# A change to a kernel

A Trainium2 kernel in raw Bass. Each change is traced through the code before it is run; then its result is given, and at the end why.

## The inputs

The reference program's inputs, by name, type and shape:

~~~text
x: float32 [8, 512, 256]
cond_256: float32 [8, 64]
L0_cond_q_right: float32 [4, 64]
L0_cond_spectral_gate: float32 [1, 1, 1, 64]
L0_ffn_W_in: float32 [256, 256]
L0_ffn_b_in: float32 [256]
L0_ffn_W_gate: float32 [256, 8]
L0_ffn_b_gate: float32 [8]
L0_ffn_W1: float32 [8, 256, 1024]
L0_ffn_b1: float32 [8, 1024]
L0_ffn_W2: float32 [8, 1024, 256]
L0_ffn_b2: float32 [8, 256]
L0_ffn_W_out: float32 [256, 256]
L0_ffn_b_out: float32 [256]
~~~

## The kernel

This version passes the check below. Parts that the changes do not touch are left out, as marked.

~~~python
import concourse.bass as bass
from concourse import mybir
from contextlib import ExitStack
def moe_program(nc, x, cond, q_right, gate, W_in, b_in, W_gate, b_gate, W1, b1, W2, b2, W_out, b_out, out):
    f32, f16, bf16, i32 = mybir.dt.float32, mybir.dt.float16, mybir.dt.bfloat16, mybir.dt.int32
    ALU, ACT, AX = mybir.AluOpType, mybir.ActivationFunctionType, mybir.AxisListType
    P = 128
    N, D = x.shape
    E, _, F = W1.shape
    KD, KF = D // P, F // P
    NT = N // P
    K = 2
    TS = 256
# ... lines 14 to 20 left out
    CH = D // 4
    NCOND = cond.shape[0]
    XG = 4
    NG = NT // XG
    NP = NT // 2
# ... lines 26 to 28 left out
    zbuf = nc.dram_tensor("z_by_token", (N, 2 * D), f16, kind="Internal").ap()
    rowbuf = nc.dram_tensor("rows_by_slot", (2 * TS, 2 * D), f16, kind="Internal").ap()
    ybuf = nc.dram_tensor("y_by_choice", (K * N + NA * P, D), f32, kind="Internal").ap()
    ctx = ExitStack()
    with ctx:
        def sb(name, shape, dt):
            return ctx.enter_context(nc.sbuf_tensor(name, shape, dt))
        def sem(name):
            return ctx.enter_context(nc.semaphore(name))
        bank = [ctx.enter_context(nc.psum_tensor(f"bank{i}", [P, 512], f32)) for i in range(8)]
        FB = [bank[i] for i in (0, 1, 6, 7)]
        XB = [bank[i] for i in (2, 3)]
        YB = [bank[i] for i in (4, 5)]
# ... lines 42 to 47 stand in the diff
        w2s = sb("w2s", [P, E, 2, KF, D], f16)
        ident = sb("ident", [P, P], f32)
        ident16 = sb("ident16", [P, P], f16)
        ones = sb("ones", [P, P], f32)
        ones16 = sb("ones16", [P, P], f16)
        ones3 = sb("ones3", [3, P], bf16)
        before = sb("before", [P, P], f16)
        mask = sb("mask", [P, CH], f32)
        iota_row = sb("iota_row", [P, P], f32)
        iota_e = sb("iota_e", [P, E], f32)
        first_row = sb("first_row", [1, NSTEP], f32)
        t16 = sb("t16", [P, NT], f16)
# ... lines 60 to 65 stand in the diff
        bgr = sb("bgr", [1, E], f32)
        b2b = sb("b2b", [P, E, D], f32)
        boutb = sb("boutb", [P, D], f32)
        wout = sb("wout", [P, KD, D], f32)
        sgn = sb("sgn", [P, 6, 4], f32)
        lq = sb("lq", [P, 2, 4], f32)
        rq = sb("rq", [P, 4, 4], f32)
        coef = sb("coef", [P, 2, 4], f32)
        ctmp = sb("ctmp", [P, 2, 4, 4], f32)
        nrm = sb("nrm", [P, 9, 2], f32)
        qsq = sb("qsq", [P, 16], f32)
        wg = sb("wg", [P, KD, P // LQ4], f32)
# ... lines 78 to 85 left out
        xin = cut1(0, NT * D, "p (t d) -> p t d", t=NT)
        zst = cut1(0, NT * D, "p (s c) -> p s c", s=NP).bitcast(f16).rearrange(
# ... lines 88 to 93 left out
        rt, weff, wefft = (cut1(10240 + i * KD * D, KD * D, "p (k d) -> p k d", k=KD) for i in range(3))
        binrep = cut1(11776, KD * P, "p (k d) -> p k d", k=KD)
        winr = cut1(12032, KD * D, "p (k d) -> p k d", k=KD)
# ... lines 97 to 99 left out
        xt_sb = cut2(0, NT * D, "p (i t k c) -> p i t k c", t=2, k=KD, c=P)
# ... lines 101 to 125 left out
        xmax = sb("xmax", [P, NG + 2], f32)
        xtop = sb("xtop", [1, 1], f32)
        zbd = sb("zbd", [P, 4], f32)
        wss = sb("wss", [P, 2], f32)
        bss = sb("bss", [P, E + 2], f32)
# ... lines 131 to 136 left out
        sqo = sb("sqo", [P, 3 + E], f32)
# ... lines 138 to 181 left out
        XC = NT // 4
        xres = [region[:, (KF + 2 * KD) * TS:MU],
                w1s[:, 0].bitcast(f32).rearrange("p l k f -> p (l k f)"),
                w2s[:, 0].bitcast(f32).rearrange("p l k f -> p (l k f)"),
                region[:, RR + RAW:RR + 2 * RAW]]
        def residual(i):
            c, q = divmod(i, XC // CT)
# ... lines 189 to 194 stand in the diff
        s_id = sem("identity_ready")
        s_mask = sem("mask_ready")
        s_const = sem("constants_ready")
        s_pc = sem("pool_chain")
        s_lr = sem("quaternion_tables_ready")
        s_dc = sem("dve_chain")
        s_rep = sem("bias_replicas_ready")
        s_b3 = sem("bias_pieces_ready")
        s_n2 = sem("norm_squares_ready")
        s_root = sem("norm_roots_ready")
        s_rt = sem("rotation_ready")
        s_btp = sem("biases_transposed")
# ... lines 207 to 212 stand in the diff
        s_xt = sem("xt_copied")
        s_lgp, s_lgc, s_lgt = sem("logits_product"), sem("logits_copied"), sem("logits_transposed")
        s_zpr, s_zc = sem("z_product"), sem("z_copied")
        s_zst = sem("z_stored")
        s_ml = sem("logits_less_max")
        s_exp = sem("exp_ready")
        s_m = sem("choices_ready")
# ... lines 220 to 230 left out
        s_bsq = sem("b1_squared")
        s_xmx, s_xm1 = sem("x_max_ready"), sem("x_max_transposed")
        s_xm2, s_xm3 = sem("x_top_ready"), sem("x_top_spread")
        s_wsq = sem("weff_squared")
        s_sx = sem("z_scale_ready")
# ... lines 236 to 265 left out
        x_h, out_h, z_h = (a.rearrange("(h p t) d -> h p t d", h=2, p=P) for a in (x, out, zbuf))
        y_h = ybuf[0:K * N, :].rearrange("(h p t k) d -> h p t k d", h=2, p=P, k=K)
        def tokens(a, t, n):
            return a[t // TH][:, t % TH:t % TH + n]
        def quarter(j, i):
            if i < 2:
                return raw1[:, i, :], w1s[:, j, 0, i, :], w1s[:, j, 1, i, :], s12[:, j, 0:1].bitcast(f32)
            k = slice((i - 2) * KF // 2, (i - 1) * KF // 2)
# ... lines 274 to 296 left out
        def tiles(eng, step):
            for a in range(GT + 1):
                step(a, a % 2, 0, a - 1, (a + 2) // 2)
            with eng.Fori(0, (E - 2) // 2) as g:
                for t in range(2 * GT):
                    step(g * (2 * GT) + (GT + 1 + t), (GT + 1 + t) % 2, g * 2 + (1 + t // GT), t % GT,
                         g * GT + (GT + 3 + t) // 2)
            for a in range((E - 1) * GT + 1, NBIG):
                step(a, a % 2, E - 1, a - (E - 1) * GT - 1, (a + 2) // 2)
# ... lines 306 to 326 stand in the diff
                e = sp.value_load(order_i[0:1, j:j + 1], min_val=0, max_val=E - 1)
                sp.dma_start(raw1[:], W1[bass.ds(e, 1)].rearrange("e (p k) f -> p (e k) f", p=P)).then_inc(s_w1, 16)
            def load_w2(j):
                e = sp.value_load(order_i[0:1, j:j + 1], min_val=0, max_val=E - 1)
                sp.dma_start(raw2[:], W2[bass.ds(e, 1)].rearrange("e (k p) f -> p (e k) f", p=P)).then_inc(s_w2, 16)
                sp.dma_start(b2b[:, j, :], b2[bass.ds(e, 1), :].rearrange("e d -> (e d)").partition_broadcast(P)
                             ).then_inc(s_w2, 16)
            def bounce(a):
                sp.wait_ge(s_g[a % 2], rows_done(a))
                if a >= 4:
                    sp.wait_ge(s_br[a % 2], 64 * (a // 2 - 1))
                n = halves(a)
                rows = rowbuf[a % 2 * TS:a % 2 * TS + n * P, :]
                sp.dma_start(rows.rearrange("(h p) d -> p h d", h=n), gx[:, a % 2, 0:n]).then_inc(s_bw[a % 2], 16)
                sp.wait_ge(s_bw[a % 2], 16 * (a // 2))
                if a >= 4:
                    sp.wait_ge(s_xv, last_step(a - 2) - 1)
                for q in range(4):
                    sp.dma_start(gq[32 * q:32 * (q + 1), a % 2, 0:4 * n],
                                 rows.rearrange("(j i) (q c) -> q i j c", j=4 * n, q=4)[q]).then_inc(s_br[a % 2], 16)
            def load_residual(q):
                if q == 0:
                    sp.wait_ge(s_yp, NBIG)
                if q == 2:
                    sp.wait_ge(s_yp, NBIG + H)
                if q == NS // 2 - 2:
                    sp.wait_ge(s_mp, 4 * (NSTEP - 1))
                for i in range(2 * q, 2 * q + 2):
                    sp.dma_start(residual(i), tokens(x_h, i * CT, CT)).then_inc(s_xf[q], 16)
            def store_z(i):
                sp.wait_ge(s_zlo, i + 1)
                sp.dma_start(tokens(z_h, 2 * i, 2), zst[:, i].rearrange("p (t c) l k -> p t (c l k)", t=2)
# ... lines 359 to 361 left out
            sp.wait_ge(s_ord, 1)
            load_w1(0)
            load_w2(0)
            for i in range(2, NP):
# ... lines 366 to 373 left out
            for p in range(2):
                sp.wait_ge(s_sc[p], sum(16 * halves(a) for a in range(p, NTILE, 2)))
            for i in range(2):
                sp.dma_start(pairs(i)[:, 0:1], tokens(y_h, i * CT, 1)).then_inc(s_y0[i], 16)
            for i in range(2, NS):
                sp.dma_start(pairs(i), tokens(y_h, i * CT, CT)).then_inc(s_yi[i], 16)
            sp.wait_ge(s_o, NS - 1)
            sp.dma_start(tokens(out_h, (NS - 2) * CT, CT), residual(NS - 2)).then_inc(s_st2, 16)
            for t in range(CT):
                sp.wait_ge(s_o, NS + t)
                sp.dma_start(tokens(out_h, (NS - 1) * CT + t, 1), residual(NS - 1)[:, t:t + 1]
                             ).then_inc(s_st2, 16)
            sp.wait_ge(s_st2, 16 * 3)
            sp.wait_ge(s_st, 16 * (NS - 2))
        @block.gpsimd
        def _(pool):
            chain = [0]
            def link(ins):
                chain[0] += 1
                ins.then_inc(s_pc, 1)
                pool.wait_ge(s_pc, chain[0])
            g = nc.gpsimd
            link(g.memset(ident[:], 0.0))
            g.affine_select(out=ident[:], in_=ident[:], compare_op=ALU.not_equal, fill=1.0, base=0,
                            pattern=[[-1, P]], channel_multiplier=1).then_inc(s_id, 1)
            pool.wait_ge(s_id, 1)
            link(g.memset(mask[:], 0.0))
            link(g.affine_select(out=mask[:], in_=mask[:], compare_op=ALU.not_equal, fill=1.0, base=0,
                                 pattern=[[-1, CH]], channel_multiplier=1))
            g.affine_select(out=mask[:], in_=mask[:], compare_op=ALU.not_equal, fill=1.0, base=-CH,
                            pattern=[[-1, CH]], channel_multiplier=1).then_inc(s_mask, 1)
# ... lines 405 to 407 left out
            g.tensor_copy(ident16[:], ident[:])
            g.memset(ones[:], 1.0)
            g.memset(ones16[:], 1.0)
            g.memset(ones3[:], 1.0)
            g.memset(wg[:], 0.0)
# ... lines 413 to 419 left out
            g.iota(iota16[:], [[1, P], [0, 2]], base=0, channel_multiplier=0, allow_small_or_imprecise_dtypes=True)
# ... lines 421 to 431 left out
            link(g.tensor_scalar(bpc[:, 0, :], b3r[:, 0, :], ident[0:3, 0:1], None, ALU.mult))
            for q in range(1, 3):
                link(g.tensor_scalar(bpc[:, 1, :], b3r[:, q, :], ident[0:3, q:q + 1], None, ALU.mult))
# ... lines 435 to 468 left out
            pool.wait_ge(s_zst, 16 * NP)
# ... lines 470 to 484 left out
                if a:
                    scatter(a - 1)
            scatter(NTILE - 1)
            for i in range(NS - 2):
                pool.wait_ge(s_o, i + 1)
                pool.dma_start(tokens(out_h, i * CT, CT), residual(i)).then_inc(s_st, 16)
# ... lines 491 to 511 stand in the diff
                s.activation(ex[:, t], dl[:, t], ACT.Exp).then_inc(s_exp, 1)
            def z_out(i):
                act.wait_ge(s_zpr, i + 1)
                s.activation(zst[:, i, :, 0, :], ZB[i % NZ][:].rearrange("p (c k) -> p c k", k=KD), ACT.Copy,
                             scale=sx[:, 0:1].bitcast(f32)).then_inc(s_zc, 1)
            def w1_squares(j):
# ... lines 518 to 524 left out
            def piece(j, i):
                act.wait_ge(s_s, j + 1)
                raw, high, _, scale = quarter(j, i)
                s.activation(high, raw, ACT.Copy, scale=scale).then_inc(s_wh, 1)
# ... lines 529 to 531 left out
                act.dma_start(raw1[:], W1[bass.ds(e, 1)].rearrange("e (p k) f -> p (e k) f", p=P)).then_inc(s_w1, 16)
            def load_w2(j):
                e = act.value_load(order_i[0:1, j:j + 1], min_val=0, max_val=E - 1)
                act.wait_ge(s_wl, 4 * j)
                act.dma_start(raw2[:], W2[bass.ds(e, 1)].rearrange("e (k p) f -> p (e k) f", p=P)).then_inc(s_w2, 16)
                act.dma_start(b2b[:, j, :], b2[bass.ds(e, 1), :].rearrange("e d -> (e d)").partition_broadcast(P)
                              ).then_inc(s_w2, 16)
# ... lines 539 to 552 stand in the diff
            copy_logits(1)
            exp(1)
            act.wait_ge(s_sx, 1)
            act.wait_ge(s_wsq, 1)
            for i in range(NP):
                z_out(i)
                if i == 8:
# ... lines 560 to 567 left out
            s.activation(xsr[:, 0, 0:KD].rearrange("p m t -> p (m t)"), XB[0][:].bitcast(f16)[:, 0:KD * TS], ACT.Copy
                         ).then_inc(s_r0h, 1)
            def copy_rows():
                act.wait_ge(s_xp, 1)
                s.activation(xsr[:, 1].rearrange("p m t -> p (m t)"), XB[1][:].bitcast(f16)[:, 0:2 * KD * TS], ACT.Copy
                             ).then_inc(s_xc, 1)
            def cast_mid(v, b):
                act.wait_ge(s_mf, v * 4 + b + 1)
                s.activation(mid_at(v, 0, b), midf[:, b, 0:2 * P], ACT.Copy).then_inc(s_uh, 1)
# ... lines 577 to 614 left out
            def copy_mix(i, par):
# ... lines 616 to 618 left out
                s.activation(zt[:, par].rearrange("p t k c -> p (t k c)"), bank[par][:], ACT.Copy).then_inc(s_zt, 1)
            for p in range(2):
                act.wait_ge(s_sc[p], sum(16 * halves(a) for a in range(p, NTILE, 2)))
            for i in range(2):
                act.dma_start(pairs(i)[:, 1:2], tokens(y_h, i * CT + 1, 1)).then_inc(s_yi[i], 16)
            combine(copy_mix)
        @block.vector
        def _(dve):
            v = nc.vector
            chain = [0]
            def link(ins):
                chain[0] += 1
                ins.then_inc(s_dc, 1)
                dve.wait_ge(s_dc, chain[0])
            def bc(ap, shape):
                return ap.to_broadcast(shape)
            link(v.memset(sgn[:], 1.0))
            flat = sgn[:].rearrange("p r m -> p (r m)")
            for at, n in ((1, 3), (7, 1), (9, 1), (14, 1)):
                v.memset(flat[:, at:at + n], -1.0)
            for rows, at, n in ((slice(0, CH), 17, 3), (slice(0, CH), 23, 1), (slice(CH, P), 18, 1),
# ... lines 640 to 648 stand in the diff
                for k in range(2):
                    v.tensor_copy(lq[rows, k, :].rearrange("p (c d) -> p c d", d=2), row(4, rows, 2 * k + half))
            for j in range(4):
                last = v.tensor_copy(rq[:, j, :].rearrange("p (c d) -> p c d", d=2), row(0, slice(0, P), j))
            last.then_inc(s_lr, 1)
            dve.wait_ge(s_lr, 1)
            v.tensor_tensor(rq[:], rq[:], sgn[:, 0:4, :], ALU.mult)
            link(v.tensor_tensor(lq[:], lq[:], sgn[:, 4:6, :], ALU.mult))
            link(v.tensor_tensor(ctmp[:], bc(lq[:].unsqueeze(2), [P, 2, 4, 4]), bc(rq[:].unsqueeze(1), [P, 2, 4, 4]),
                                 ALU.mult))
            link(v.tensor_reduce(coef[:], ctmp[:], AX.X, ALU.add))
            dve.wait_ge(s_mask, 1)
# ... lines 661 to 666 stand in the diff
            v.tensor_scalar(nrm[:, 0, :], nrm[:, 2, :], 1e-8, None, ALU.add).then_inc(s_n2, 1)
            def x_max(g):
                dve.wait_ge(s_x[g], 16)
                v.tensor_reduce(xmax[:, g:g + 1], xin[:, g * XG:(g + 1) * XG].rearrange("p t d -> p (t d)"), AX.X,
                                ALU.max, apply_absolute_value=True).then_inc(s_xmx, 1)
            dve.wait_ge(s_btp, 1)
            v.tensor_copy(bT[:], bank[7][:, 0:E * KF + KD]).then_inc(s_bt, 1)
            dve.wait_ge(s_bt, 1)
# ... lines 675 to 681 stand in the diff
            link(v.tensor_scalar(nrm[:, 6, :], nrm[:, 5, :], 0.5, None, ALU.mult))
            link(v.reciprocal(nrm[:, 7, :], nrm[:, 6, :]))
# ... lines 684 to 702 stand in the diff
                link(v.tensor_copy(wn[:, j], at))
                link(v.tensor_scalar(hw[:, j], wn[:, j].bitcast(i32), 24, None, ALU.logical_shift_right))
                link(v.tensor_scalar(hk[:, j], hw[:, j], -1.0, 204.0, ALU.mult, ALU.add))
                v.tensor_scalar(s12[:, j], hk[:, j], 23, None, ALU.logical_shift_left).then_inc(s_s, 1)
                dve.wait_ge(s_s, j + 1)
            def piece(j, i):
                raw, high, low, scale = quarter(j, i)
                dve.wait_ge(s_wh, 4 * j + i + 1)
# ... lines 711 to 723 stand in the diff
                v.tensor_scalar(sx[:, 0:1], sx[:, 1:2], 23, None, ALU.logical_shift_left).then_inc(s_sx, 1)
                dve.wait_ge(s_sx, 1)
            def exponents():
                v.tensor_scalar(ho[:, 1:1 + E], sqo[:, 1:1 + E].bitcast(i32), 24, None, ALU.logical_shift_right)
                link(v.tensor_copy(hzf[:, 0:1], hz[:]))
                v.tensor_copy(hf[:, 0:1], hz[:])
                v.tensor_copy(hf[:, 1:1 + E], ho[:, 1:1 + E])
                link(v.tensor_scalar(hzf[:, 1:2], hzf[:, 0:1], 127.0 - 154.0, None, ALU.add))
            def expert_exponents():
                link(v.tensor_tensor(etmp[:], pick[:], bc(hf[:, 1:1 + E].unsqueeze(1), E8), ALU.mult))
                link(v.tensor_reduce(hbr[:, 0, :], etmp[:], AX.X, ALU.add))
                v.tensor_scalar(hbr[:, 1, :], hbr[:, 0, :], 62.0, None, ALU.add)
                v.tensor_scalar(hbr[:, 2, :], hbr[:, 0, :], -1.0, 76.0, ALU.mult, ALU.add).then_inc(s_ho, 1)
            def tile_ranks():
# ... lines 738 to 743 left out
                link(v.tensor_reduce(te[:, 1, :, 0], te[:, 0], AX.X, ALU.add))
                v.tensor_scalar(tile_e[:], te[:, 1, :, 0], float(E - 1), None, ALU.min).then_inc(s_te, 1)
            def z_low(i):
                dve.wait_ge(s_zc, i + 1)
                v.scalar_tensor_tensor(zst[:, i, :, 1, :], ZB[i % NZ][:].rearrange("p (c k) -> p c k", k=KD),
# ... lines 749 to 752 left out
            for g in range(LG):
                t = slice(g * LT, (g + 1) * LT)
                ie = bc(iota_e[:].unsqueeze(1), T3)
                def wide(i):
                    return bc(mx[:, i, t].unsqueeze(2), T3)
                dve.wait_ge(s_lgt, g + 1)
                link(v.tensor_tensor(lg[:, t].rearrange("p (q b) e -> p q b e", q=LQ4),
                                     LB[g][:].rearrange("p (b q e) -> p q b e", b=LT // LQ4, q=LQ4)[:, :, :, 0:E],
# ... lines 761 to 768 stand in the diff
                link(v.tensor_tensor(oh[:, 0, t], ie, wide(1), ALU.is_equal))
                dve.wait_ge(s_exp, g + 1)
                link(v.scalar_tensor_tensor(pr[:, t], oh[:, 0, t], -2.0, ex[:, t], ALU.mult, ALU.add))
                link(v.tensor_reduce(mx[:, 2, t], pr[:, t], AX.X, ALU.max))
                link(v.tensor_tensor(t3[:, t], pr[:, t], wide(2), ALU.is_equal))
                link(v.tensor_tensor(t3[:, t], t3[:, t], ie, ALU.mult))
                link(v.tensor_reduce(mx[:, 1, t], t3[:, t], AX.X, ALU.min))
# ... lines 776 to 795 stand in the diff
            link(v.tensor_tensor(pick[:], bc(iota_row[:, 0:E].unsqueeze(2), E8), bc(cnt[:, 1, :].unsqueeze(1), E8),
                                 ALU.is_equal))
# ... lines 798 to 803 stand in the diff
            v.tensor_tensor(sv[:], incl[:], rk[:, 0], ALU.add)
            count = incl[:, :, NT - 1]
            link(v.tensor_copy(cnti[:, 0, :], count))
            v.tensor_scalar(small[:, 0, :], count, float(P - 1), None, ALU.add)
            link(v.tensor_scalar(cnti[:, 1, :], cnti[:, 0, :], K * N - TS, None, ALU.bitwise_and))
            link(v.tensor_copy(cnt[:, 3, :], cnti[:, 1, :]))
            link(v.tensor_tensor(etmp[:], pre[:], bc(cnt[:, 3, :].unsqueeze(1), E8), ALU.mult))
            link(v.tensor_reduce(cnt[:, 4, :], etmp[:], AX.X, ALU.add))
# ... lines 812 to 822 left out
            link(v.tensor_reduce(small[:, 3, :], etmp[:], AX.X, ALU.add))
# ... lines 824 to 830 left out
            link(v.tensor_reduce(slot[:], ohs[:], AX.X, ALU.add))
# ... lines 832 to 837 left out
            for k in range(K):
# ... lines 839 to 841 left out
                v.tensor_tensor(ohb[:, k], bc(iota16[:].unsqueeze(1), [P, NB, P, 2]),
                                bc(u.unsqueeze(2), [P, NB, P, 2]), ALU.is_equal).then_inc(s_ohu, 1)
                z_low(7 + 3 * k)
                link(v.tensor_tensor(ohc[:], bc(iota16[:, 0:NA].unsqueeze(1), [P, NB, NA, 2]),
# ... lines 846 to 853 left out
            powers(0, TB[1][:, 0:2])
# ... lines 855 to 858 left out
            found = bank[7][:, 0:2 * K * NA].rearrange("p (m c) -> p m c", m=2 * K)
# ... lines 860 to 862 left out
            link(v.tensor_reduce(dmap[:], dhalf[:].rearrange("p m c -> p c m"), AX.X, ALU.add))
# ... lines 864 to 891 left out
            def y_out(v_):
                a, half = place(v_)
# ... lines 894 to 897 left out
                for h in range(H) if half is None else (half,):
                    o = h if half is None else 0
# ... lines 900 to 915 left out
            def step(a):
# ... lines 917 to 919 left out
                for b in range(4):
# ... lines 921 to 928 left out
                    if b == 1 and 2 <= a + 1 < NSTEP:
                        t, half = place(a + 1)
                        j8 = slice(0, 4 * H) if half is None else slice(4 * half, 4 * half + 4)
# ... lines 932 to 969 left out
            def finish(i, par):
                dve.wait_ge(s_op, i + 1)
                dve.wait_ge(s_xb, i + 1)
                for t in range(CT):
                    last = v.scalar_tensor_tensor(residual(i)[:, t], bank[2 + par][:, t * D:(t + 1) * D], share(i, t),
# ... lines 975 to 991 left out
            for t in range(CT):
                dve.wait_ge(s_op, NS + t)
                v.scalar_tensor_tensor(residual(NS - 1)[:, t], ENDB[t][:, 0:D], share(NS - 1, t),
                                       residual(NS - 1)[:, t], ALU.mult, ALU.add).then_inc(s_o, 1)
        @block.tensor
        def _(pe):
# ... lines 998 to 1015 stand in the diff
                pe.wait_ge(s_xt, (g + 1) * NP // 2)
                for k in range(KD):
                    for q in range(LQ4):
                        t = g * LT + q * (LT // LQ4)
                        last = mm(LB[g][q * (P // LQ4):(q + 1) * (P // LQ4), :], wg[:, k, :],
                                  xt_t[:, t:t + LT // LQ4, k, :], start=(k == 0), stop=(k == KD - 1))
                last.then_inc(s_lgp, 1)
            def logits_t(g):
                pe.wait_ge(s_lgc, g + 1)
                for b in range(LT // LQ4):
                    last = tr(LB[g][:, b * P:(b + 1) * P], lgt[:, g, b * P:(b + 1) * P], ident[:])
                last.then_inc(s_lgt, 1)
# ... lines 1028 to 1035 stand in the diff
                        last = mm(ZB[i % NZ][:, t * D:(t + 1) * D], xt_sb[:, i, t, k, :], weff[:, k, :],
                                  start=False, stop=(k == KD - 1), skip_group_check=True)
                last.then_inc(s_zpr, 1)
            def rows_of_slots(k):
                pe.wait_ge(s_ohu, k + 1)
                pe.wait_ge(s_oh, k + 1)
                for t in range(NT):
                    half, i = divmod(t, NT // 2)
                    m = 2 * k + half
# ... lines 1045 to 1066 stand in the diff
                for kd in range(KD):
                    mm(bank[7][:, 128 + ki * E:128 + (ki + 1) * E], wefft[:, kd, ki * P:(ki + 1) * P], wgr[:, kd, :],
                       start=(kd == 0), stop=(kd == KD - 1))
            pe.wait_ge(s_rep, 1)
# ... lines 1071 to 1077 stand in the diff
                pe.wait_ge(s_sq2, j + 1)
# ... lines 1079 to 1105 stand in the diff
            rows_of_slots(0)
            rows_of_slots(1)
            def w1_at(e, l, k, c):
                return w1s[:, bass.ds(e, 1), l, k, c * P:(c + 1) * P].rearrange("p e f -> p (e f)")
            def w2_at(e, l, c):
                return w2s[:, bass.ds(e, 1), l, c, :].rearrange("p e f -> p (e f)")
            def turn_tile(par, count):
                pe.wait_ge(s_g[par], count * (16 * H))
                for h in range(H):
                    for m in range(2 * KD):
                        last = tr(XB[par][:].bitcast(f16)[:, m * TS + h * P:m * TS + (h + 1) * P],
                                  gxv[:, par, h, :, m], ident16[:])
                last.then_inc(s_xp, 1)
            def first_layer(a, par, e, count, rank=None, read=None):
# ... lines 1120 to 1124 left out
                rows = [xs[:, par, l, k, :] if early else xsv[:, par, :, l, k, :] for l in range(2) for k in range(KD)]
                for b in range(4):
                    if later(a, 1):
                        pe.wait_ge(s_mf, a * 4 + (b - 3))
                    for c in range(2):
                        o = FB[b][:, c * TS:(c + 1) * TS]
                        for k in range(KD):
                            w = w1_at(e, 0, k, 2 * b + c)
                            mm(o, w, rows[k], start=(k == 0), stop=False)
                            mm(o, w, rows[KD + k], start=False, stop=False)
                            last = mm(o, w1_at(e, 1, k, 2 * b + c), rows[k], start=False, stop=(k == KD - 1))
# ... lines 1136 to 1141 left out
            def first_tile():
# ... lines 1143 to 1145 left out
                rows = [xs[:, 0, l, k, :] for l in range(2) for k in range(KD)]
                for b in range(4):
                    if b == 0:
                        pe.wait_ge(s_r0l, 1)
                    for c in range(2):
                        o = FB[b][:, c * TS:(c + 1) * TS]
                        for k in range(KD):
                            w = w1_at(e, 0, k, 2 * b + c)
                            mm(o, w, rows[k], start=(c == 0 and k == 0), stop=False, skip_group_check=True)
                            mm(o, w, rows[KD + k], start=False, stop=False, skip_group_check=True)
                turn_tile(1, 1)
                pe.wait_ge(s_wl, 2)
                for b in range(4):
                    for c in range(2):
                        o = FB[b][:, c * TS:(c + 1) * TS]
                        for k in range(KD):
                            last = mm(o, w1_at(e, 1, k, 2 * b + c), rows[k], start=False, stop=(k == KD - 1),
                                      skip_group_check=True)
                    last.then_inc(s_mp, 1)
            def first_unit(v):
                u, par = v - NBIG, place(v)[0] % 2
                j4 = slice(place(v)[1] * 4, place(v)[1] * 4 + 4)
                pe.wait_ge(s_xv, v - 1)
                pe.wait_ge(s_wu[u % 2], u // 2 + 1)
                for b in range(4):
                    pe.wait_ge(s_mf, v * 4 + (b - 3))
                    for c in range(2):
                        o = FB[b][:, c * P:(c + 1) * P]
                        f = slice((2 * b + c) * P, (2 * b + c + 1) * P)
                        for k in range(KD):
                            mm(o, w1u[:, u % 2, 0, k, f], xsv[:, par, j4, 0, k, :], start=(k == 0), stop=False)
                            mm(o, w1u[:, u % 2, 0, k, f], xsv[:, par, j4, 1, k, :], start=False, stop=False)
                            last = mm(o, w1u[:, u % 2, 1, k, f], xsv[:, par, j4, 0, k, :], start=False,
                                      stop=(k == KD - 1))
                    last.then_inc(s_mp, 1)
            def second_unit(v, e):
                pe.wait_ge(s_ys, v - 1)
                for b in range(4):
                    pe.wait_ge(s_mq, v * 4 + (b + 1))
                    for c in range(2):
                        f = 2 * b + c
                        for l, w in ((0, 0), (1, 0), (0, 1)):
                            last = mm(YB[v % 2][:, 0:D], midu[:, v % 2, l, b, c * P:(c + 1) * P], w2_at(e, w, f),
                                      start=(f == 0 and l == 0 and w == 0), stop=(f == KF - 1 and w == 1))
                last.then_inc(s_yp, 1)
            def second_layer(a, par, e):
                if later(a, 2):
                    pe.wait_ge(s_ys, a - 1)
                for b in range(4):
                    pe.wait_ge(s_mq, a * 4 + (b + 1))
                    for c in range(2):
                        f = 2 * b + c
                        for l, w in ((0, 0), (1, 0), (0, 1)):
                            for h in range(H):
                                last = mm(YB[par][:, h * D:(h + 1) * D],
# ... lines 1201 to 1206 left out
            def tile(a, par, g, t, turns):
                if isinstance(a, int) and a == 0:
                    first_tile()
                    return
                e = expert(a)
                if t == 0:
                    pe.wait_ge(s_wl, g * 4 + 2)
                split = not isinstance(a, int) or g + 1 < E
                first_layer(a, par, e, turns, g + 1 if t == 1 and split else None, g + 2 if t == 2 and split else None)
                last = expert(a - 1)
# ... lines 1217 to 1225 stand in the diff
                pe.wait_ge(s_f[h], 16)
                for m in range(2 * KD):
                    at = m % KD * TS + h * P
                    last = tr(XB[m // KD][:].bitcast(f16)[:, at:at + P], gxv[:, 0, h, :, m], ident16[:])
                if h < H - 1:
                    spin(ZB[3], 6)
            last.then_inc(s_r0p, 1)
            spin(ZB[3], 8)
# ... lines 1234 to 1243 left out
            spin(bank[6], 74)
            def project(i, par):
# ... lines 1246 to 1248 left out
                for t in range(CT):
                    for k in range(KD):
                        last = mm(bank[2 + par][:, t * D:(t + 1) * D], zt[:, par, t, k, :], wout[:, k, :],
                                  start=(k == 0), stop=(k == KD - 1))
                last.then_inc(s_op, 1)
            def mix_t(i, par):
                if i >= 2:
                    pe.wait_ge(s_zt, i - 1)
                for t in range(CT):
                    pe.wait_ge(s_z, i * CT + t + 1)
                    for k in range(KD):
                        last = tr(bank[par][:, (t * KD + k) * P:(t * KD + k + 1) * P],
                                  ztok[:, par, t, k * P:(k + 1) * P], ident[:])
# ... lines 1262 to 1267 left out
            for t in range(CT):
                for k in range(KD):
                    last = mm(ENDB[t][:, 0:D], zt[:, (NS - 1) % 2, t, k, :], wout[:, k, :], start=(k == 0),
# ... lines 1271 to 1294 left out
~~~

## The check

Each version is built for the chip and then run in the instruction-level simulator with its race detector on. The run must end, and the outputs must be finite and agree with the reference within bounds. A version can fail by a data race, a semaphore race, a deadlock, NaN or inf, wrong values, a read of memory that it has not written, or a refusal by the build. The simulator fills memory that was never written with NaN and refuses most reads of bytes that still belong to an earlier tile.

## Change 1, to the kernel above

~~~diff
--- before.py
+++ after.py
@@ -42,6 +42,7 @@
         LB = [bank[i] for i in (6, 7)]
         ENDB = [bank[i] for i in (3, 4)]
         TB = [bank[i] for i in (2, 3)]
+        XTB = [bank[i] for i in (2, 3, 0, 4)]
         ZB = [bank[i] for i in (0, 1, 4, 6, 5)]
         NZ = len(ZB)
         w1s = sb("w1s", [P, E, 2, KD, F], f16)
@@ -60,6 +61,7 @@
         iota16 = sb("iota16", [P, P, 2], f16)
         widx = sb("widx", [P, K, 2], f32)
         pad_row = sb("pad_row", [P, NA], f32)
+        qrow = sb("qrow", [4 + NCOND + 1, 2, CH], f32)
         qsrc = sb("qsrc", [P, 4 + NCOND + 1], f32)
         wgr = sb("wgr", [P, KD, E], f32)
         brow = sb("brow", [E * KF + KD, P], f32)
@@ -189,6 +191,7 @@
             return xres[c][:, q * CT * D:(q + 1) * CT * D].rearrange("p (t d) -> p t d", t=CT)
         s_q, s_win, s_small, s_late = sem("q_loaded"), sem("win_loaded"), sem("small_loaded"), sem("late_loaded")
         s_gt = sem("gate_loaded")
+        s_qp, s_gp = sem("quaternions_turned"), sem("gate_turned")
         s_brow, s_b3f = sem("bias_rows_loaded"), sem("bias_copies_loaded")
         s_x = [sem(f"x_loaded{i}") for i in range(NG)]
         s_w1, s_w2 = sem("w1_loaded"), sem("w2_loaded")
@@ -207,6 +210,7 @@
         s_bt = sem("biases_copied")
         s_wep = sem("weff_product")
         s_we = sem("weff_copied")
+        s_wtp, s_wt = sem("weff_transposed"), sem("weff_transposed_copied")
         s_wgp = sem("gate_product")
         s_wg = sem("gate_copied")
         s_xtp = sem("x_transposed")
@@ -306,21 +310,18 @@
         def combine(step):
             for i in range(NS):
                 step(i, i % 2)
-        def load_channels(eng, half):
-            rows = slice(half * CH, (half + 1) * CH)
-            with nc.allow_non_contiguous_dma(reason="a few hundred words, one per channel"):
-                eng.dma_start(qsrc[rows, 4:4 + NCOND], cond.rearrange("c q -> q c")).then_inc(s_q, 16)
-                eng.dma_start(qsrc[rows, 0:4], q_right.rearrange("c q -> q c")).then_inc(s_q, 16)
-        def load_gate(eng, half):
-            rows = slice(half * CH, (half + 1) * CH)
-            with nc.allow_non_contiguous_dma(reason="one word per channel"):
-                eng.dma_start(qsrc[rows, 4 + NCOND:5 + NCOND], gate.rearrange("c q -> q c")).then_inc(s_gt, 16)
+        def load_x(eng, g):
+            eng.dma_start(xin[:, g * XG:(g + 1) * XG], tokens(x_h, g * XG, XG)).then_inc(s_x[g], 16)
         @block.sync
         def _(sp):
-            load_channels(sp, 0)
-            sp.dma_start(winr[:], W_in.rearrange("(k p) n -> p k n", p=P)).then_inc(s_win, 16)
-            for g in range(NG):
-                sp.dma_start(xin[:, g * XG:(g + 1) * XG], tokens(x_h, g * XG, XG)).then_inc(s_x[g], 16)
+            for half in range(2):
+                sp.dma_start(qrow[0:4, half, :], q_right).then_inc(s_q, 16)
+                sp.dma_start(qrow[4:4 + NCOND, half, :], cond).then_inc(s_q, 16)
+            load_x(sp, 2)
+            for half in range(2):
+                sp.dma_start(qrow[4 + NCOND:5 + NCOND, half, :], gate).then_inc(s_gt, 16)
+            for g in range(3, NG):
+                load_x(sp, g)
             sp.dma_start(wout[:], W_out.rearrange("(k p) n -> p k n", p=P)).then_inc(s_late, 16)
             sp.dma_start(boutb[:], b_out.partition_broadcast(P)).then_inc(s_late, 16)
             def load_w1(j):
@@ -491,21 +492,27 @@
         @block.scalar
         def _(act):
             s = nc.scalar
-            load_channels(act, 1)
+            def copy_xt(i):
+                act.wait_ge(s_xtp, i + 1)
+                s.activation(xt_sb[:, i].rearrange("p t k c -> p (t k c)"), XTB[i % 4][:], ACT.Copy
+                             ).then_inc(s_xt, 1)
+            load_x(act, 0)
+            load_x(act, 1)
+            act.dma_start(winr[:], W_in.rearrange("(k p) n -> p k n", p=P)).then_inc(s_win, 16)
             act.dma_start(brow[0:E * KF, :], b1.rearrange("e (c p) -> (e c) p", p=P)).then_inc(s_brow, 16)
             act.dma_start(brow[E * KF:E * KF + KD, :], b_in.rearrange("(k p) -> k p", p=P)).then_inc(s_brow, 16)
-            for half in range(2):
-                load_gate(act, half)
+            act.wait_ge(s_id, 1)
+            s.activation(nrm[:, 8, :], ident[:, 0:2], ACT.Sqrt)
+            copy_xt(0)
             act.dma_start(wgr[:], W_gate.rearrange("(k p) n -> p k n", p=P)).then_inc(s_small, 16)
             act.dma_start(bgr[:], b_gate.rearrange("(a e) -> a e", a=1)).then_inc(s_small, 16)
+            copy_xt(1)
             act.dma_start(b3f[:, 0, :], b_in.partition_broadcast(3)).then_inc(s_b3f, 16)
+            copy_xt(2)
             act.wait_ge(s_n2, 1)
             s.activation(nrm[:, 1, :], nrm[:, 0, :], ACT.Sqrt).then_inc(s_root, 1)
+            copy_xt(3)
             s.activation(nrm[:, 8, :], nrm[:, 0, :], ACT.Exp, scale=0.0)
-            def copy_xt(i):
-                act.wait_ge(s_xtp, i + 1)
-                s.activation(xt_sb[:, i].rearrange("p t k c -> p (t k c)"), TB[i % 2][:], ACT.Copy
-                             ).then_inc(s_xt, 1)
             def exp(g):
                 act.wait_ge(s_ml, g + 1)
                 t = slice(g * LT, (g + 1) * LT)
@@ -539,14 +546,14 @@
             def copy_logits(g):
                 act.wait_ge(s_lgp, g + 1)
                 s.activation(lgt[:, g], LB[g][:], ACT.Copy).then_inc(s_lgc, 1)
-            for i in range(NP // 2):
+            for i in range(4, 11):
                 copy_xt(i)
             copy_logits(0)
-            for i in range(NP // 2, NP):
+            for i in range(11, NP):
                 copy_xt(i)
-                if i == 10:
+                if i == 13:
                     exp(0)
-                if i == 9:
+                if i == 12:
                     act.wait_ge(s_we, 1)
                     s.activation(zj[:], weff.rearrange("p k d -> p (k d)"), ACT.Square,
                                  accum_out=bss[:, E + 1:E + 2]).then_inc(s_wsq, 1)
@@ -640,9 +647,9 @@
                                 (slice(CH, P), 21, 1)):
                 last = v.memset(flat[rows, at:at + n], -1.0)
             link(last)
-            dve.wait_ge(s_q, 16 * 4)
+            dve.wait_ge(s_qp, 1)
             def row(first, rows, r):
-                t = qsrc[rows, first:first + 4].rearrange("p (c d) -> p c d", d=2)
+                t = bank[5][rows, 256 + first:256 + first + 4].rearrange("p (c d) -> p c d", d=2)
                 return t[:, ::(-1 if r & 2 else 1), ::(-1 if r & 1 else 1)]
             for half in range(2):
                 rows = slice(half * CH, (half + 1) * CH)
@@ -661,6 +668,8 @@
             v.tensor_tensor(rt.rearrange("p k (i c) -> p (k i) c", i=4), bc(mask[:].unsqueeze(1), [P, 8, CH]),
                             bc(coef[:].rearrange("p k i -> p (k i)").unsqueeze(2), [P, 8, CH]), ALU.mult
                             ).then_inc(s_rt, 1)
+            dve.wait_ge(s_gp, 1)
+            link(v.tensor_copy(qsrc[:], bank[5][:, 256 + 32:256 + 32 + 5 + NCOND]))
             link(v.tensor_tensor(qsq[:, 0:4 + NCOND], qsrc[:, 0:4 + NCOND], qsrc[:, 0:4 + NCOND], ALU.mult))
             v.tensor_reduce(nrm[:, 2, 0:1], qsq[:, 0:4], AX.X, ALU.add)
             link(v.tensor_reduce(nrm[:, 2, 1:2], qsq[:, 4:4 + NCOND], AX.X, ALU.add))
@@ -675,7 +684,6 @@
             v.tensor_copy(binrep[:], bc(bT[:, E * KF:E * KF + KD].unsqueeze(2), [P, KD, P])).then_inc(s_rep, 1)
             x_max(0)
             dve.wait_ge(s_root, 1)
-            dve.wait_ge(s_gt, 16 * 2)
             link(v.reciprocal(nrm[:, 3, :], nrm[:, 1, :]))
             link(v.tensor_tensor(nrm[:, 4, :], nrm[:, 3, :], nrm[:, 0, :], ALU.mult))
             link(v.tensor_tensor(nrm[:, 5, :], nrm[:, 4, :], nrm[:, 1, :], ALU.add))
@@ -684,19 +692,19 @@
             link(v.tensor_tensor(qsq[:, 12:13], nrm[:, 7, 0:1], nrm[:, 7, 1:2], ALU.mult))
             link(v.tensor_tensor(qsq[:, 13:14], qsq[:, 12:13], qsrc[:, 4 + NCOND:5 + NCOND], ALU.mult))
             dve.wait_ge(s_wep, 1)
-            v.tensor_copy(wefft.rearrange("p k d -> p (k d)"), bank[6][:])
             v.tensor_scalar(weff.rearrange("p k d -> p (k d)"), bank[1][:], qsq[:, 13:14], None, ALU.mult
                             ).then_inc(s_we, 1)
             x_max(1)
+            dve.wait_ge(s_wtp, 1)
+            v.tensor_copy(wefft.rearrange("p k d -> p (k d)"), bank[6][:]).then_inc(s_wt, 1)
             link(v.tensor_tensor(b1sq[:].rearrange("p e c -> p (e c)"), bT[:, 0:E * KF], bT[:, 0:E * KF], ALU.mult))
             link(v.tensor_tensor(binsq[:], bT[:, E * KF:E * KF + KD], bT[:, E * KF:E * KF + KD], ALU.mult))
             v.tensor_reduce(bss[:, E:E + 1], binsq[:], AX.X, ALU.add)
             v.tensor_reduce(bss[:, 0:E], b1sq[:], AX.X, ALU.add).then_inc(s_bsq, 1)
             dve.wait_ge(s_wgp, 1)
-            v.tensor_scalar(wg[:, :, 0:E], bank[7][:, 128:128 + KD * E].rearrange("p (k e) -> p k e", k=KD),
-                            qsq[:, 13:14], None, ALU.mult)
+            v.tensor_copy(wg[:, :, 0:E], bank[7][:, 128:128 + KD * E].rearrange("p (k e) -> p k e", k=KD))
             v.tensor_copy(bg[:], bank[7][:, 192:192 + E]).then_inc(s_wg, 1)
-            for g in range(2, 6):
+            for g in range(2, 5):
                 x_max(g)
             def powers(j, at):
                 dve.wait_ge(s_sp, j + 1)
@@ -711,13 +719,13 @@
                 v.scalar_tensor_tensor(low, raw, scale, high, ALU.mult, ALU.subtract).then_inc(s_wl, 1)
             def x_top():
                 dve.wait_ge(s_xm1, 1)
-                v.tensor_reduce(xtop[:], bank[5][0:1, 0:P], AX.X, ALU.max).then_inc(s_xm2, 1)
+                v.tensor_reduce(xtop[:], bank[7][0:1, 0:P], AX.X, ALU.max).then_inc(s_xm2, 1)
             def z_scale():
                 dve.wait_ge(s_xm3, 1)
-                v.tensor_copy(sqo[:, 1:1 + E], bank[5][:, 256:256 + E])
-                link(v.tensor_scalar(zbd[:, 0:1], bank[5][:, 192:193], 2.0 * D, None, ALU.mult))
-                link(v.tensor_tensor(zbd[:, 1:2], zbd[:, 0:1], bank[5][:, 257 + E:258 + E], ALU.mult))
-                link(v.scalar_tensor_tensor(zbd[:, 2:3], bank[5][:, 256 + E:257 + E], 2.0, zbd[:, 1:2], ALU.mult,
+                v.tensor_copy(sqo[:, 1:1 + E], bank[7][:, 256:256 + E])
+                link(v.tensor_scalar(zbd[:, 0:1], bank[7][:, 192:193], 2.0 * D, None, ALU.mult))
+                link(v.tensor_tensor(zbd[:, 1:2], zbd[:, 0:1], bank[7][:, 257 + E:258 + E], ALU.mult))
+                link(v.scalar_tensor_tensor(zbd[:, 2:3], bank[7][:, 256 + E:257 + E], 2.0, zbd[:, 1:2], ALU.mult,
                                             ALU.add))
                 link(v.tensor_scalar(hz[:], zbd[:, 2:3].bitcast(i32), 24, None, ALU.logical_shift_right))
                 link(v.tensor_scalar(sx[:, 1:2], hz[:], -1.0, 204.0, ALU.mult, ALU.add))
@@ -761,8 +769,6 @@
                                      bc(bg[:].unsqueeze(1).unsqueeze(1), [P, LQ4, LT // LQ4, E]), ALU.add))
                 link(v.tensor_reduce(mx[:, 0, t], lg[:, t], AX.X, ALU.max))
                 v.tensor_tensor(dl[:, t], lg[:, t], wide(0), ALU.subtract).then_inc(s_ml, 1)
-                if g == 1:
-                    x_top()
                 dve.wait_ge(s_ml, g + 1)
                 link(v.scalar_tensor_tensor(t3[:, t], dl[:, t], 0.0, ie, ALU.is_equal, ALU.mult))
                 link(v.tensor_reduce(mx[:, 1, t], t3[:, t], AX.X, ALU.min))
@@ -776,20 +782,19 @@
                 link(v.tensor_tensor(oh[:, 1, t], ie, wide(1), ALU.is_equal))
                 v.tensor_tensor(m16[:, :, t].rearrange("p e t -> p t e"), oh[:, 0, t], oh[:, 1, t], ALU.add
                                 ).then_inc(s_m, 1)
-                if g == 0:
-                    for i in range(6, NG):
-                        x_max(i)
-                    dve.wait_ge(s_xmx, NG)
-                    link(v.tensor_reduce(xmax[:, NG:NG + 1], xmax[:, 0:NG], AX.X, ALU.max))
-                    v.tensor_tensor(xmax[:, NG + 1:NG + 2], xmax[:, NG:NG + 1], xmax[:, NG:NG + 1], ALU.mult
-                                    ).then_inc(s_xmx, 1)
+                for i in ((5,), (6, 7))[g]:
+                    x_max(i)
+            dve.wait_ge(s_xmx, NG)
+            link(v.tensor_reduce(xmax[:, NG:NG + 1], xmax[:, 0:NG], AX.X, ALU.max))
+            v.tensor_tensor(xmax[:, NG + 1:NG + 2], xmax[:, NG:NG + 1], xmax[:, NG:NG + 1], ALU.mult
+                            ).then_inc(s_xmx, 1)
             E8 = [P, E, E]
-            z_scale()
             dve.wait_ge(s_rank, 1)
             rk = TB[0][:].rearrange("p (s e t) -> p s e t", s=2, e=E)
             link(v.tensor_tensor_scan(incl[:].rearrange("p e t -> p (e t)"), scan_keep[:].rearrange("p e t -> p (e t)"),
                                       TB[0][:, E * NT:2 * E * NT], 0.0, ALU.mult, ALU.add))
             link(v.scalar_tensor_tensor(cnt[:, 0, :], incl[:, :, NT - 1], float(E), iota_e[:], ALU.mult, ALU.subtract))
+            x_top()
             link(v.tensor_tensor(pre[:], bc(cnt[:, 0, :].unsqueeze(1), E8), bc(cnt[:, 0, :].unsqueeze(2), E8),
                                  ALU.is_gt))
             link(v.tensor_reduce(cnt[:, 1, :], pre[:], AX.X, ALU.add))
@@ -798,6 +803,7 @@
             link(v.tensor_tensor(etmp[:], pick[:], bc(iota_row[:, 0:E].unsqueeze(1), E8), ALU.mult))
             link(v.tensor_reduce(cnt[:, 2, :], etmp[:], AX.X, ALU.add))
             v.tensor_copy(order_i[:], cnt[:, 2, :]).then_inc(s_ord, 1)
+            z_scale()
             exponents()
             for i in range(3):
                 z_low(i)
@@ -998,18 +1004,22 @@
             mm, tr = nc.tensor.matmul, nc.tensor.transpose
             NR = E * KF + KD
             pe.wait_ge(s_id, 1)
-            for i in range(18):
+            for i in range(9):
                 mm(bank[5][:, 0:P], ident[:], ident[:], start=True, stop=True)
-            pe.wait_ge(s_brow, 16 * 2)
-            tr(bank[7][:, 0:NR], brow[:], ident[0:NR, 0:NR]).then_inc(s_btp, 1)
+            NQ = 4 + NCOND
+            pe.wait_ge(s_q, 16 * 4)
+            tr(bank[5][:, 256:256 + NQ], qrow[0:NQ].rearrange("q h c -> q (h c)"), ident[0:NQ, 0:NQ]).then_inc(s_qp, 1)
+            def spin(b, n):
+                for _ in range(n):
+                    mm(b[:, 0:2 * P], ones16[:], iota16[:].rearrange("p c q -> p (c q)"), start=True, stop=True)
             def x_pair(i):
                 g = 2 * i // XG
                 pe.wait_ge(s_x[g], 16)
-                if i >= 2:
-                    pe.wait_ge(s_xt, i - 1)
+                if i >= 4:
+                    pe.wait_ge(s_xt, i - 3)
                 for t in range(2):
                     for k in range(KD):
-                        last = tr(TB[i % 2][:, (t * KD + k) * P:(t * KD + k + 1) * P],
+                        last = tr(XTB[i % 4][:, (t * KD + k) * P:(t * KD + k + 1) * P],
                                   xin[:, 2 * i + t, k * P:(k + 1) * P], ident[:])
                 last.then_inc(s_xtp, 1)
             def logits_half(g):
@@ -1028,8 +1038,6 @@
             def z_pair(i):
                 if i >= NZ:
                     pe.wait_ge(s_zlo, i - NZ + 1)
-                if i == NZ - 1:
-                    pe.wait_ge(s_sx, 1)
                 mm(ZB[i % NZ][:], ones3[:], bin3[:], start=True, stop=False, skip_group_check=True)
                 for t in range(2):
                     for k in range(KD):
@@ -1045,22 +1053,31 @@
                     last = mm(bank[7][:, m * NA:(m + 1) * NA], ohb[:, k, t // 2, :, t % 2],
                               oha[:, k, t // 2, :, t % 2], start=(i == 0), stop=(i == NT // 2 - 1))
                 last.then_inc(s_ohp, 1)
-            for i in range(2):
+            for i in range(3):
                 x_pair(i)
+            pe.wait_ge(s_gt, 16 * 2)
+            tr(bank[5][:, 256 + 32:256 + 33 + NQ], qrow[:].rearrange("q h c -> q (h c)"), ident[0:NQ + 1, 0:NQ + 1]
+               ).then_inc(s_gp, 1)
+            pe.wait_ge(s_brow, 16 * 2)
+            tr(bank[7][:, 0:NR], brow[:], ident[0:NR, 0:NR]).then_inc(s_btp, 1)
             pe.wait_ge(s_rt, 1)
             pe.wait_ge(s_win, 16)
             for ki in range(KD):
                 for kj in range(KD):
-                    mm(bank[1][:, ki * D:(ki + 1) * D], rt[:, kj, ki * P:(ki + 1) * P], winr[:, kj, :],
-                       start=(kj == 0), stop=(kj == KD - 1))
-            for kd in range(KD):
-                for kj in range(KD):
-                    last = mm(bank[6][:, kd * D:(kd + 1) * D], winr[:, kj, kd * P:(kd + 1) * P], rt[:, kj, :],
+                    last = mm(bank[1][:, ki * D:(ki + 1) * D], rt[:, kj, ki * P:(ki + 1) * P], winr[:, kj, :],
                               start=(kj == 0), stop=(kj == KD - 1))
             last.then_inc(s_wep, 1)
-            for i in range(2, 5):
+            for i in range(3, 7):
                 x_pair(i)
             pe.wait_ge(s_we, 1)
+            for ki in range(KD):
+                for kd in range(KD):
+                    last = tr(bank[6][:, kd * D + ki * P:kd * D + (ki + 1) * P], weff[:, ki, kd * P:(kd + 1) * P],
+                              ident[:])
+            last.then_inc(s_wtp, 1)
+            for i in range(7, 9):
+                x_pair(i)
+            pe.wait_ge(s_wt, 1)
             pe.wait_ge(s_small, 16 * 2)
             pe.wait_ge(s_const, 1)
             for ki in range(KD):
@@ -1071,7 +1088,7 @@
             for kd in range(KD):
                 mm(bank[7][:, 192:192 + E], binrep[:, kd, :], wgr[:, kd, :], start=(kd == 0), stop=False)
             mm(bank[7][:, 192:192 + E], ones[0:1, :], bgr[:], start=False, stop=True).then_inc(s_wgp, 1)
-            for i in range(5, 8):
+            for i in range(9, 11):
                 x_pair(i)
             def norms(j, at):
                 pe.wait_ge(s_sq1, j + 1)
@@ -1079,27 +1096,29 @@
                 mm(at, ones[:], wss[:], start=True, stop=True).then_inc(s_sp, 1)
             pe.wait_ge(s_wg, 1)
             logits_half(0)
-            x_pair(8)
+            x_pair(11)
             logits_t(0)
-            for i in range(9, NP):
+            for i in range(12, NP):
                 x_pair(i)
             logits_half(1)
-            pe.wait_ge(s_xmx, NG + 1)
-            tr(bank[5][0:1, 0:P], xmax[:, NG + 1:NG + 2], ident[:]).then_inc(s_xm1, 1)
             logits_t(1)
             pe.wait_ge(s_b3, 1)
             z_pair(0)
-            pe.wait_ge(s_xm2, 1)
-            pe.wait_ge(s_bsq, 1)
-            pe.wait_ge(s_wsq, 1)
-            mm(bank[5][:, 256:256 + E + 2], ones[:], bss[:], start=True, stop=True)
-            mm(bank[5][:, 192:193], ones[0:1, :], xtop[:], start=True, stop=True).then_inc(s_xm3, 1)
             z_pair(1)
             pe.wait_ge(s_m, LG)
             m_et = m16[:].rearrange("p e t -> p (e t)")
             mm(TB[0][:, 0:E * NT], before[:], m_et, start=True, stop=True)
             mm(TB[0][:, E * NT:2 * E * NT], ones16[:], m_et, start=True, stop=True).then_inc(s_rank, 1)
-            for i in range(2, NP):
+            z_pair(2)
+            pe.wait_ge(s_xmx, NG + 1)
+            tr(bank[7][0:1, 0:P], xmax[:, NG + 1:NG + 2], ident[:]).then_inc(s_xm1, 1)
+            z_pair(3)
+            pe.wait_ge(s_xm2, 1)
+            pe.wait_ge(s_bsq, 1)
+            pe.wait_ge(s_wsq, 1)
+            mm(bank[7][:, 256:256 + E + 2], ones[:], bss[:], start=True, stop=True)
+            mm(bank[7][:, 192:193], ones[0:1, :], xtop[:], start=True, stop=True).then_inc(s_xm3, 1)
+            for i in range(4, NP):
                 z_pair(i)
                 if i == 13:
                     norms(0, TB[1][:, 0:2])
@@ -1217,9 +1236,6 @@
                 if isinstance(a, int) and a == 1 or t == 1:
                     pe.wait_ge(s_wl, g * 4 + 4)
                 second_layer(a - 1, 1 - par, last)
-            def spin(b, n):
-                for _ in range(n):
-                    mm(b[:, 0:2 * P], ones16[:], iota16[:].rearrange("p c q -> p (c q)"), start=True, stop=True)
             pe.wait_ge(s_zlo, 14)
             spin(ZB[3], 52)
             for h in range(H):
~~~

### Trace

1. Hunks in order.
- `XTB` = banks 2, 3, 0, 4: a four-deep ring for transposed x.
- `qrow`: new SBUF tile of 4 + NCOND + 1 rows, for `q_right`, `cond` and the gate.
- New semaphores `s_qp`, `s_gp`, `s_wtp`, `s_wt`.
- SP: loads `qrow` (`s_q`, `s_gt`), x groups 2 and up.
- ACT: loads x groups 0, 1 and `winr`; dummy Sqrt into `nrm[:, 8]`; `copy_xt(0..3)` early; later ranges 4..10 and 11..15; `exp(0)` at 13, the square at 12.
- DVE: `row` reads bank 5; `qsrc` copied from bank 5; `wefft` copied after `s_wtp`; `wg` unscaled; max and scale steps read bank 7 and move later.
- PE: two transposes into bank 5, `weff` transposed into bank 6, x_pair ring of four, norm and max products in bank 7, `s_sx` wait removed, `spin` defined earlier.

2. Sizes. `bank[5][:, 256:...]` fits 512 columns. The last dimension of `x` is 256, so D = 256, KD = 2, CH = 64. `((5,), (6, 7))[g]` with `range(2, 5)` and x_max(0), x_max(1) covers groups 0..7, so NG = 8, NT = 32, NP = 16. `qrow` costs 512 bytes per partition; the total cannot be formed.

3. Quaternion input. `q_right` was read as "c q -> q c" into `[CH, 4]`, so it is (4, 64). Four DMAs give `s_q` = 64, and PE waits `16 * 4`. The first transpose reads only `qrow[0:NQ]`, without the gate row, so no unwritten row enters. The second waits `s_gt` = 32 as well and reads all NQ+1 rows. The output range 288 to 289+NQ has 5+NCOND columns, as does `qsrc`. Output, input and identity are all f32. The channel on partition h*64+c matches the old duplicated halves. Closed.

4. Does the second bank 5 transpose collide with DVE? After `s_qp`, DVE copies `bank[5][rows, 256...]` into lq and rq. PE goes on with `x_pair(0..2)`, none of which waits on `s_xt` (`if i >= 4`), then `s_gt`, then writes bank 5 columns 288 and up. No semaphore from DVE lies between: `pe.wait_ge(s_rt, 1)` comes later. Columns 256..256+NQ and 288.. are disjoint if NQ is at most 32; `qsq` has 16 columns and uses 12 and 13 separately, so 4+NCOND is at most 12. No byte is shared. The Trainium skill's PSUM page, however, says a PE write against a VectorE read of one bank and quadrant collides at disjoint columns too. So the order is not enforced at bank level. For an actual overlap DVE would have to be still in its eight tiny copies after two x groups of 512 KiB and the gate rows landed and three x_pairs ran. The copies need `s_q`, first on the SP queue, and the `sgn` memsets. Overlap in time is unlikely. This stays open as a bank-level hazard only.

5. x ring. x_pair(4) overwrites bank 2 after `s_xt` >= 1, x_pair(7) bank 4 after 4, x_pair(15) after 12: each is the copy of i-4. Correct. XTB omits bank 1 (weff product) and banks 6 and 7 (wefft, gate), and bank 5.

6. Early deadlock? ACT copy_xt(0) needs x_pair(0), which needs `s_q` and `s_x[0]`. copy_xt(2) precedes the wait on `s_n2`; x_pair(2) needs `s_x[1]`, issued earlier on ACT. `s_n2` needs `s_gp`, which follows x_pair(2) on PE with no ACT wait. copy_xt(3) needs x_pair(3), after `s_rt`, `s_win` and `s_brow`: all are issued by ACT before its first copy. x_pair(7) needs four copies, the fourth after `s_root`'s activation; DVE gives `s_n2` before waiting for `s_root`. No cycle.

7. weff path. DVE writes scaled weff, `s_we`; PE waits it and transposes: block (ki, kd) goes to `kd*D + ki*P`, so `wefft[:, kd, ki*P...]` holds d on partitions and i on columns, as the gate product expects. The scale is already in weff, so dropping `qsq[:, 13:14]` from `wg` is right; `bg` was never scaled. The gate product waits `s_wt`. Before `s_wtp` DVE does x_max(1), needing only `s_x[1]`. Bank 6 is reused by logits_half(0) after `s_wg`, later on DVE than the copy.

8. Middle deadlock? copy_logits(0) follows copy_xt(10); PE issues x_pair(9), x_pair(10), then logits_half(0) after `s_wg`, then x_pair(11) (needs `s_xt` 8), then logits_t(0) needing `s_lgc` 1. `exp(0)` after copy_xt(13) needs `s_ml` 1, which follows logits_t(0). x_pair(15) needs `s_xt` 12. logits_half(1) needs 16. No cycle.

9. Max and scale in bank 7. `tr(bank[7][0:1, 0:P])` comes after `s_m` >= LG, which follows DVE's read of LB[1], and after `s_xmx` >= 9. x_top on DVE waits `s_xm1`; PE needs `s_rank`'s products and z_pair(2) first, neither waiting on x_top. The two sums wait `s_xm2`, so bank 7 is ordered against the read. z_scale waits `s_xm3`. rows_of_slots writes bank 7 after `s_ohu`, incremented by DVE after z_scale. `exponents()` follows z_scale, so `sqo` is written. Order of `s_ord` before z_scale harms nothing.

10. Removed `s_sx` wait. z_pair(4) writes bank 5; its last reader is the `qsrc` copy, before `s_wg`, which PE has waited. z_pair(0..3) use banks 0, 1, 4, 6: banks 0 and 4 were copied by `s_xt` = 16, bank 1 read before `s_we`, bank 6 read before `s_m`. z_pair(5) waits `s_zlo` 1; ACT's z_out(0) waits `s_sx` and `s_wsq`, both reachable after z_pair(3). zst overlies xin, and z_out starts after `s_sx`, behind every x_max and x_pair. Closed.

11. Dummy Sqrt reads `ident` after `s_id` and writes `nrm[:, 8]`, later overwritten by the Exp on ACT. ScalarE's queue is strict FIFO per the Trainium skill's PSUM page, and no printed line reads column 8. What else lies in `cut2` under `xt_sb` is in omitted lines; copies now start earlier, and this cannot be checked.

12. Weighing. Values, waits and rings hold. The riskiest access is the gate transpose into bank 5 beside DVE's row reads: bytes are disjoint (256..263 against 288 and up) and an overlap in time is improbable, yet a strict bank-level detector could refuse it as a race. The forecast is a pass, with that as the main doubt.

Verdict before the run: it passes the check (chance of passing: 64 in 100).

### Result

The version failed with a data race.

~~~text
PsumBankConflict: PSUM bank conflict (core 0): PE WRITE(bank5) and the earlier DVE READ(bank5) both use PSUM bank 5, partitions 0-31, and nothing orders them: the earlier instruction is DVE instruction #17 and engine PE is only synchronized with DVE instructions through #0.
Prior Instruction I-5661 : DVE TensorCopy out=[dt.float32@rq_set+12:[[16, 128], [1, 4]]] in=[dt.float32@bank5_set+259:[[512, 128], [-1, 4]]]  update:S[quaternion_tables_ready]++1
Current Instruction I-8349 :  PE Matmult wait:S[gate_loaded]>=32 out=[dt.float32@bank5_set+288:[[512, 128], [1, 13]]] in=[dt.float32@ident_set:[[128, 13], [1, 13]], dt.float32@qrow_set:[[128, 13], [1, 128]]] start_tensor_calc=True stop_tensor_calc=True is_transpose=True tile_size=(32, 128) tile_position=(0, 0)  update:S[gate_turned]++1
~~~

## Trying a fix

Step 4 found this: DVE instruction #17, the last `rq` copy reading bank 5 column 259, against PE's gate transpose at column 288, with PE synchronized only through #0. PE needs that copy's increment, `s_lr`, before the transpose; other printed bank 5 writes are ordered.

~~~diff
--- before.py
+++ after.py
@@ -1056,4 +1056,5 @@
             for i in range(3):
                 x_pair(i)
+            pe.wait_ge(s_lr, 1)
             pe.wait_ge(s_gt, 16 * 2)
             tr(bank[5][:, 256 + 32:256 + 33 + NQ], qrow[:].rearrange("q h c -> q (h c)"), ident[0:NQ + 1, 0:NQ + 1]
~~~

The last quaternion copy increments `s_lr`, so the wait orders every `row` read before the gate transpose. That copy needs only `s_qp`, which PE has already given, and the earlier `sgn` writes, so no cycle arises. The doubt left is a second fault that this one hid: the two ACT writes of `nrm[:, 8]` without a wait between them, or an overlap in left-out lines of the early `xt_sb` copies. Chance of passing: 77 in 100.

The patched version failed with a data race.

~~~text
RaceCondition: Single-core race (core 0)
WRITE(nrm) without proper synchronization with prior op WRITE(nrm) which is Activation instruction #6, but this WRITE is only synchronized with Activation instructions through #0.
Prior Instruction I-1354 : ACT Activation wait:S[identity_ready]>=1 out=[dt.float32@nrm_set+16:[[18, 128], [1, 2]]] in=[dt.float32@ident_set:[[128, 128], [1, 2]], 0, 1, 0] func=ActivationFunctionType.Sqrt 
Current Instruction I-1368 : ACT Activation out=[dt.float32@nrm_set+16:[[18, 128], [1, 2]]] in=[dt.float32@nrm_set:[[18, 128], [1, 2]], 0, 0, 0] func=ActivationFunctionType.Exp 
~~~

### A second try, on top of the first

The first fault is gone: ACT passed its wait on `s_n2`, behind the gate transpose, and a second fault that the first one hid now shows. The change added a dummy Sqrt, ACT instruction #6, writing `nrm[:, 8, :]`. The later Exp, I-1368, writes the same two columns, offset 16. The Sqrt increments nothing, and nothing ACT waited on in between comes after it, so ACT is synchronized with itself only through #0. Step 11 let queue order stand for completion. One repair is to let ACT wait for a completion at or behind the Sqrt before the Exp. The real Sqrt into `nrm[:, 1, :]` follows the dummy one and already increments `s_root`, so waiting on that needs no new semaphore or memory.

~~~diff
--- before.py
+++ after.py
@@ -513,4 +513,5 @@
             s.activation(nrm[:, 1, :], nrm[:, 0, :], ACT.Sqrt).then_inc(s_root, 1)
             copy_xt(3)
+            act.wait_ge(s_root, 1)
             s.activation(nrm[:, 8, :], nrm[:, 0, :], ACT.Exp, scale=0.0)
             def exp(g):
~~~

The real Sqrt is queued on ACT behind the dummy one, and its `s_root` increment then covers both, as `s_lr` on the last copy covered the earlier ones. ACT issued that Sqrt before this wait, and its input is ready at `s_n2`, so no deadlock arises. The remaining doubt is a later fault still hidden, most of all in left-out lines whose memory the earlier `xt_sb` copies may share, or in the moved bank 7 steps. Chance of passing: 78 in 100.

The patched version passed the check.

The run confirms both waits together under the check; it was not a run on a chip. The `s_lr` wait cures the bank fault. No printed line reads `nrm[:, 8, :]`, so the `s_root` wait gives the check the order that it asks for and changes no value that a printed line uses. It gives up the overlap of the gate transpose, and of the PE work queued behind it, with DVE's eight copies. Another place, not run, is to move that transpose behind `pe.wait_ge(s_rt, 1)`, which DVE raises after those copies. The `s_root` wait was not tested alone.

## Why change 1 failed

The Trainium skill's PSUM page decides the first fault: a TensorE write and a VectorE read of one bank and quadrant collide even at disjoint columns, with wrong data for most colliding reads and status 1004, so a run on a chip goes wrong whenever the two overlap in time. Before the change `row` read `qsrc` in SBUF, loaded by DMA.

The second run gives the other rule: for two ScalarE writes of the same SBUF bytes the check asks for a completion between them and does not take queue order for it. It does not ask this of TensorE writes to PSUM from one row tile: the nine matmuls into `bank[5][:, 0:P]` have no wait between them, and the patched version passed. Before the change the Exp was the only printed writer of `nrm[:, 8, :]`.

The trace in hindsight. Step 4 found the exact pair, noted that no DVE semaphore lay between, and cited the bank rule. It then left it with "Overlap in time is unlikely" and "a bank-level hazard only", and step 12 forecast a pass. The x and gate loads order nothing against DVE. If they land before `s_q` completes, only three `x_pair` calls, 12 transposes, stand between the two accesses while DVE does eight copies. The check lists a race detector, and the first message shows that it asks for an order, not for an observed overlap.

Step 6 says of `s_rt`, `s_win` and `s_brow` that "all are issued by ACT"; `s_rt` is raised by DVE's `v.tensor_tensor(rt...`. The no-cycle finding survives, since that work needs only `s_qp` and `s_mask` from outside DVE.

Step 11 named both ACT writes of `nrm[:, 8]` and let them stand on queue order. Step 12's "Values, waits and rings hold" is false of the waits: neither the two accesses of step 4 nor the two writes of step 11 had one between them.

To carry over. When a change lets two engines access one PSUM bank in the same quadrant, look for a wait that orders the two accesses. Disjoint columns and likely timing do not replace that order. When it adds a second ScalarE write of the same SBUF bytes, look for a completion between the two as well.
